# A change to a kernel

A Trainium2 kernel in raw Bass. Each change is traced through the code before it is run; then its result is given, and at the end why.

## The inputs

From the reference program:

~~~python
kernel_name = 'mk_flamingo_gated_d1_seqx_r8_84c938'
~~~

The reference program's inputs, by name, type and shape:

~~~text
x: float32 [32, 128, 128]
ctx_1024: float32 [32, 128, 128]
g_xattn: float32 [1]
g_ffn: float32 [1]
L0_xattn_W_qkv: float32 [128, 384]
L0_xattn_b_qkv: float32 [384]
L0_xattn_W_out: float32 [128, 128]
L0_xattn_b_out: float32 [128]
L0_ffn_Wg: float32 [128, 8]
L0_ffn_W1: float32 [8, 128, 512]
L0_ffn_b1: float32 [8, 512]
L0_ffn_W2: float32 [8, 512, 128]
L0_ffn_b2: float32 [8, 128]
~~~

## The kernel

This version passes the check below. Parts that the changes do not touch are left out, as marked.

~~~python
import struct
from contextlib import ExitStack
import concourse.bass as bass
from concourse import mybir
F32 = mybir.dt.float32
BF16 = mybir.dt.bfloat16
U32 = mybir.dt.uint32
ALU = mybir.AluOpType
ACT = mybir.ActivationFunctionType
AX = mybir.AxisListType
P = 128
GB = 4
# ... lines 13 to 17 left out
def flamingo_kernel(nc, x, ctx_in, g_xattn, g_ffn, w_qkv, b_qkv, w_out, b_out, wg, w1, b1, w2, b2, consts, out):
    B, L, D = x.shape
    E, _, F = w1.shape
    T = B * L
    CAP = -(-T // E)
    DE = D + E
    HEADS = 16
    HD = D // HEADS
    HV = 32
    SCALE = float(HD) ** -0.5
    NG = B // GB
    GT = GB * L
    SLOTS = len(Q_PARTS)
    HALF = P // 2
    HH = HEADS // 2
    KR = HALF - 2
    FC = F // P
    ET = CAP // P
    NONE = 2 * T
    FIRST, LAST = -8, 4 * (NG - 1) + 11
    assert L == P and D == P and CAP == 4 * P and F == 4 * P and E == 8
    with ExitStack() as ctx:
        def sb(name, shape, dt=F32):
            return ctx.enter_context(nc.sbuf_tensor(name, shape, dt))
        def ps(name, banks=2):
            return ctx.enter_context(nc.psum_tensor(name, [P, banks, 512], F32))
        def sem(name):
            return ctx.enter_context(nc.semaphore(name))
        def sem2(name):
            return [sem(name + "0"), sem(name + "1")]
        rec_dram = nc.dram_tensor("rec_dram", (T, REC), F32).ap()
        S = ps("S")
        TS = ps("TS")
        O = ps("O", 1)
        M = ps("M", 1)
        X = ps("X")
        cst = sb("cst", [P, 2 * P + GB * E + B])
        ident = cst[:, 0:P]
# ... lines 56 to 58 left out
        ones_b = sb("ones_b", [P, P], BF16)
# ... lines 60 to 63 left out
        bq_s = sb("bq_s", [P, 1])
        bv = sb("bv", [P, D])
        wout = sb("wout", [P, D])
        wout_g = sb("wout_g", [P, DE])
# ... lines 68 to 73 stand in the diff
        gains = sb("gains", [P, 2])
        tg = sb("tg", [P, 2])
        pool_c = sb("pool_c", [P, 3, GB])
        zeros = sb("zeros", [P, REC])
# ... lines 78 to 81 left out
        cT = [sb(f"cT{i}", [P, GT]) for i in range(2)]
# ... lines 83 to 93 left out
        qp = [sb(f"qp{i}", [P, HH, GT], BF16) for i in range(3)]
        kp = [sb(f"kp{i}", [P, HH, GT], BF16) for i in range(3)]
        vals = [sb(f"vals{i}", [P, GB, HEADS, HV]) for i in range(2)]
# ... lines 97 to 108 left out
        rec = [sb(f"rec{i}", [P, GB, D + DE]) for i in range(3)]
        lmax = sb("lmax", [P, GB])
        ldif = sb("ldif", [P, GB, E])
        lexp = sb("lexp", [P, GB, E])
        lsum = sb("lsum", [P, GB])
# ... lines 114 to 124 stand in the diff
        w2s = [sb(f"w2s{i}", [P, FC, D]) for i in range(2)]
        b1_all = sb("b1_all", [P, E, FC])
        b2_all = sb("b2_all", [P, E, D])
# ... lines 128 to 131 left out
        xeT = [sb(f"xeT{i}", [P, CAP]) for i in range(2)]
# ... lines 133 to 137 left out
        s_cst, s_wqkv, s_bias, s_late = sem("s_cst"), sem("s_wqkv"), sem("s_bias"), sem("s_late")
        s_zero, s_vset, s_tanh, s_pset, s_gain = sem("s_zero"), sem("s_vset"), sem("s_tanh"), sem("s_pset"), sem("s_gain")
        x_in = [sem(f"x_in{i}") for i in range(NG)]
        c_in, m_in = sem2("c_in"), sem2("m_in")
        q_in, k_in = [sem(f"q_in{i}") for i in range(3)], [sem(f"k_in{i}") for i in range(3)]
        x1_out = [sem(f"x1_out{i}") for i in range(3)]
        sent = [sem(f"sent{i}") for i in range(3)]
        p_cT, p_xT, p_q, p_k, p_v = sem("p_cT"), sem("p_xT"), sem("p_q"), sem("p_k"), sem("p_v")
        g_zero = sem("g_zero")
        g_vals, a_pad, v_pad, g_pad = sem("g_vals"), sem("a_pad"), sem("v_pad"), sem("g_pad")
        p_back, a_O = sem("p_back"), sem("a_O")
        p_S, p_m, p_T, p_O, p_oT, p_at = sem("p_S"), sem("p_m"), sem("p_T"), sem("p_O"), sem("p_oT"), sem("p_at")
        p_xl, p_pos, p_wm, p_wT, p_wl = sem("p_xl"), sem("p_pos"), sem("p_wm"), sem("p_wT"), sem("p_wl")
# ... lines 151 to 162 stand in the diff
        g_fence, a_qf, a_kf = sem("g_fence"), sem("a_qf"), sem("a_kf")
        q_rest, k_rest = sem("q_rest"), sem("k_rest")
        w1_in, w2_in, xe_in, xr_in, fin_out = sem2("w1_in"), sem2("w2_in"), sem2("xe_in"), sem2("xr_in"), sem2("fin_out")
        b12_in, v_b1 = sem("b12_in"), sem("v_b1")
        p_eT, p_H, p_Y = sem("p_eT"), sem("p_H"), sem("p_Y")
        a_eT, a_H, v_H, v_gate2, v_tok, v_res, v_fin = (sem("a_eT"), sem("a_H"), sem("v_H"), sem("v_gate2"), sem("v_tok"),
                                                        sem("v_res"), sem("v_fin"))
# ... lines 170 to 174 left out
        def is_batch(n):
            return 0 <= n < B
        def is_group(g):
            return 0 <= g < NG
        BATCH_TASKS = ("m", "at", "back", "oT")
        def x_tasks(c):
            j, g = c % GB, c // GB
            first = {1: ("v", g), 2: ("cT", g + 2), 3: ("k", g + 2)}.get(j)
            third = {0: ("xl", g), 1: ("pos", g - 2)}.get(j)
            if g + 2 == 0:
                first, third = (first, ("k", 0)) if j == 2 else (None if j == 3 else first, third)
            second = {2: ("xT", g + 2), 3: ("q", g + 2)}.get(j)
# ... lines 187 to 189 left out
            ok = lambda t: t is not None and (is_batch(t[1]) if t[0] in BATCH_TASKS else is_group(t[1]))
            return [[t for t in bank if ok(t)] for bank in (bank0, bank1, bank2)]
        before = {}
        for bank in range(3):
            last = None
            for c in range(FIRST, LAST + 1):
# ... lines 196 to 202 stand in the diff
        oT_out = M[:, 0, 2 * L:3 * L]
        o_out = O[:, 0, 0:2 * L]
        def bank_free(eng, name, idx):
            t = before[(name, idx)]
            if t is not None:
                eng.wait_ge(emptied[t[0]], t[1] + 1)
        def split(eng, ops, side, H):
# ... lines 210 to 214 left out
            ops.tensor_tensor(rest[side][:], full[side][:], first, ALU.subtract)
            ops.tensor_tensor(parts[side][p][:, 1, :], full[side][:], first, ALU.subtract).then_inc((q_rest, k_rest)[side], 1)
            eng.wait_ge((q_rest, k_rest)[side], H + 1)
            ops.tensor_tensor(parts[side][p][:, 2, :], rest[side][:], parts[side][p][:, 1, :],
                              ALU.subtract).then_inc((q_split, k_split)[side], 1)
# ... lines 220 to 225 stand in the diff
        block = ctx.enter_context(nc.Block())
        @block.sync
        def _(sp):
# ... lines 229 to 232 left out
            for i in range(2):
                for a in range(2):
                    at = i * D + a * HALF
                    sp.dma_start(bqk[a * HALF:(a + 1) * HALF, i:i + 1],
                                 b_qkv[at:at + HALF].rearrange("(h d o) -> d h o", d=HD, o=1),
                                 allow_slow_non_contiguous=True).then_inc(s_bias, 16)
            sp.dma_start(gains[:, 0:1], g_xattn.rearrange("(a n) -> a n", a=1).broadcast_to([P, 1])).then_inc(s_gain, 16)
            sp.dma_start(gains[:, 1:2], g_ffn.rearrange("(a n) -> a n", a=1).broadcast_to([P, 1])).then_inc(s_gain, 16)
# ... lines 241 to 244 left out
            def late_loads():
                sp.dma_start(wg_sb[:], wg).then_inc(s_wg, 16)
                sp.dma_start(x_sb[:, GB:2 * GB, 0:D], x_v[:, GB:2 * GB, :]).then_inc(x_in[1], 16)
                sp.dma_start(bv[:], b_qkv[2 * D:3 * D].rearrange("(a n) -> a n", a=1).broadcast_to([P, D])).then_inc(s_late, 16)
                sp.dma_start(bout[:], b_out.rearrange("(a n) -> a n", a=1).broadcast_to([P, D])).then_inc(s_late, 16)
                sp.dma_start(wout[:], w_out).then_inc(s_late, 16)
# ... lines 251 to 274 left out
            def step(c):
                j, g = c % GB, c // GB
                loads, stores = j == 0 and is_group(g + 2), j == 0 and is_group(g - 2)
                if is_batch(c - 1):
# ... lines 279 to 281 left out
                    for i in range(2):
                        sp.wait_ge((a_m, v_m)[i], c)
                        sp.dma_start(qp[G % 3][KR + i:P:HALF, :, t0:t0 + L], mrow[p][:, i, :]).then_inc(m_in[p], 16)
# ... lines 285 to 290 left out
                if stores:
                    sp.wait_ge(v_x1, GB * (g - 2) + GB)
                    sl = bass.ds((g - 2) * GB, GB)
                    sp.dma_start(out_v[:, sl, :], rec[(g - 2) % 3][:, :, D:2 * D]).then_inc(x1_out[(g - 2) % 3], 16)
# ... lines 295 to 303 left out
                if c == B + 2:
# ... lines 305 to 309 left out
                    sp.dma_start(b2_all[:], b2.rearrange("(a e) n -> a (e n)", a=1).broadcast_to([P, E * D])).then_inc(b12_in, 16)
# ... lines 311 to 315 left out
            for p in range(3):
                sp.wait_ge(sent[p], zeros_sent(p) + 16 * GB * len(range(p, NG, 3)))
# ... lines 318 to 333 left out
            for p in range(3):
                sp.wait_ge(x1_out[p], 16 * len(range(p, NG, 3)))
# ... lines 336 to 338 left out
        def _(pe):
            def group_task(name, idx):
                bank_free(pe, name, idx)
                if name == "cT":
                    pe.wait_ge(c_in[idx % 2], 16 * (idx // 2) + 16)
                    if idx == 0:
                        pe.wait_ge(s_cst, 16)
                    for k in range(GB):
                        mm = nc.tensor.transpose(X[:, 1, k * L:(k + 1) * L], c_sb[idx % 2][:, k, :], ident)
                    mm.then_inc(p_cT, 1)
                elif name == "xT":
                    pe.wait_ge(a_xn, idx + 1)
                    for k in range(GB):
                        mm = nc.tensor.transpose(X[:, 0, k * L:(k + 1) * L], xn[:, k, :], ident)
                    mm.then_inc(p_xT, 1)
                elif name == "k":
                    pe.wait_ge(a_cT, idx + 1)
                    if idx == 0:
                        pe.wait_ge(s_vset, 1)
                    nc.tensor.matmul(X[:, 1, :], wk_dh[:], cT[idx % 2][:], start=True, stop=True).then_inc(p_k, 1)
                elif name == "q":
                    pe.wait_ge(a_xT, idx + 1)
                    nc.tensor.matmul(X[:, 0, :], wq_dh[:], xnT[idx % 2][:], start=True, stop=True).then_inc(p_q, 1)
                elif name == "v":
                    for k in range(GB):
                        mm = nc.tensor.matmul(X[:, 1, k * L:(k + 1) * L], cT[idx % 2][:, k * L:(k + 1) * L],
                                              wqkv[:, 2 * D:3 * D], start=True, stop=True)
                    mm.then_inc(p_v, 1)
                elif name == "xl":
                    if idx == 0:
                        pe.wait_ge(v_wgc, 1)
                    for k in range(GB):
                        mm = nc.tensor.matmul(X[:, 1, k * E:(k + 1) * E], xnT[idx % 2][:, k * L:(k + 1) * L], wg_c[:],
                                              start=True, stop=True)
# ... lines 373 to 384 stand in the diff
                if u == 0 and n % GB == 0:
                    pe.wait_ge(q_in[b], 16 * SLOTS * (n // GB // 3 + 1))
                    pe.wait_ge(k_in[b], 16 * SLOTS * (n // GB // 3 + 1))
                for a in range(2):
                    rows = slice(a * HALF, a * HALF + KR)
                    if 2 * n + u >= 1:
                        pe.wait_ge(v_red, 2 * (2 * n + u) - 1 + a)
                    for i in range(4):
                        h = 4 * u + i
                        mm = nc.tensor.matmul(S[:, a, i * L:(i + 1) * L], qp[b][rows, h, t0:t0 + L], kp[b][rows, h, t0:t0 + L],
                                              start=True, stop=True)
                    mm.then_inc(p_S, 1)
            def shifted(n, u):
# ... lines 398 to 400 left out
                for a in range(2):
                    rows = slice(a * HALF, (a + 1) * HALF)
                    if 2 * n + u >= 1:
                        pe.wait_ge(a_exp, 2 * (2 * n + u) - 1 + a)
                    for i in range(4):
                        h = 4 * u + i
                        mm = nc.tensor.matmul(TS[:, a, i * L:(i + 1) * L], kp[b][rows, h, t0:t0 + L], qp[b][rows, h, t0:t0 + L],
                                              start=True, stop=True)
                    mm.then_inc(p_T, 1)
            def values(n, u, a):
                G, k = n // GB, n % GB
# ... lines 412 to 418 stand in the diff
                        pe.wait_ge(v_wl, 1)
                for i in range(4):
                    h = 8 * a + 4 * u + i
                    mm = nc.tensor.matmul(o_out[i * HV:(i + 1) * HV, u * L:(u + 1) * L], vals[G % 2][:, k, h, :],
                                          prob[n % 2][:, h * L:(h + 1) * L], start=(a == 0), stop=(a == 1))
                if u == 1 and a == 1:
                    mm.then_inc(p_O, 1)
            def step(c):
# ... lines 427 to 429 left out
                at_q = {0: [t for t in groups if t[0] in ("v", "cT") or t[0] == "k" and j == 3], 1: [],
                        2: [t for t in groups if t[0] in ("xT", "q", "xl") or t[0] == "k" and j == 2],
                        3: [t for t in groups if t[0] == "pos"]}
                if is_batch(c):
                    scores(c, 0)
                if is_batch(c - 2):
                    shifted(c - 2, 0)
                if is_batch(c - 1):
                    bank_free(pe, "m", c - 1)
                    pe.wait_ge(v_red, 4 * c)
                    nc.tensor.transpose(m_out, negm[(c - 1) % 2][:], ident).then_inc(p_m, 1)
                for t in at_q[0]:
                    group_task(t[0], t[1])
                if is_batch(c - 5):
                    bank_free(pe, "at", c - 5)
                    pe.wait_ge(a_oT, c - 4)
# ... lines 446 to 459 stand in the diff
                    shifted(c - 2, 1)
                for t in at_q[2]:
# ... lines 462 to 482 stand in the diff
                    pe.wait_ge(v_wT, 1)
                    nc.tensor.matmul(O[:, 0, 0:E], outT[:, 0, :], wg_c[:], start=True, stop=True)
                    nc.tensor.matmul(O[:, 0, E:2 * E], outT[:, 1, :], wg_c[:], start=True, stop=True).then_inc(p_wl, 1)
            run_steps(step)
            def turn(e):
# ... lines 488 to 490 left out
                for t in range(ET):
                    mm = nc.tensor.transpose(S[:, e % 2, t * P:(t + 1) * P], xe[e % 2][:, t, 0:D], ident)
                mm.then_inc(p_eT, 1)
            def hidden(e):
                pe.wait_ge(a_eT, e + 1)
                pe.wait_ge(w1_in[e % 2], 16 * (e // 2) + 16)
                for f in range(FC):
                    if e >= 1:
                        pe.wait_ge(a_H if f % 2 == 0 else v_H, 2 * (e - 1) + f // 2 + 1)
                    bank = (TS[:, 0, :], O[:, 0, :], TS[:, 1, :], M[:, 0, :])[f]
                    nc.tensor.matmul(bank, w1s[e % 2][:, f * P:(f + 1) * P], xeT[e % 2][:], start=True, stop=True).then_inc(p_H, 1)
            def outputs(e):
# ... lines 503 to 505 left out
                for h in range(2):
                    if e >= 1:
                        pe.wait_ge(v_fin, 2 * (e - 1) + h + 1)
                    for i in range(ET // 2):
                        t = h * (ET // 2) + i
                        for f in range(FC):
                            mm = nc.tensor.matmul(X[:, h, i * P:(i + 1) * P], hid[e % 2][:, f, t * P:(t + 1) * P],
                                                  w2s[e % 2][:, f, :], start=(f == 0), stop=(f == FC - 1))
                    mm.then_inc(p_Y, 1)
            pe.wait_ge(w1_in[0], 16)
            pe.wait_ge(v_red, 4 * B)
            for _ in range(6):
                nc.tensor.matmul(S[:, 1, :], ident, w1s[0][:], start=True, stop=True)
# ... lines 519 to 532 left out
        def _(act):
            def proj(side, H):
# ... lines 535 to 537 left out
                bias = bq_s[:, 0:1] if side == 0 else bqk[:, 1:2]
                nc.scalar.activation(full[side][:], X[:, side, :], ACT.Identity, bias=bias,
                                     scale=(SCALE, 1.0)[side]).then_inc((a_qf, a_kf)[side], 1)
            def first_part(side, H):
                act.wait_ge((a_qf, a_kf)[side], H + 1)
                if H >= 2:
                    act.wait_ge((q_in, k_in)[side][(H - 2) % 3], 16 * SLOTS * ((H - 2) // 3 + 1))
                nc.scalar.activation(parts[side][H % 2][:, 0, :], full[side][:], ACT.Copy).then_inc((a_q, a_k)[side], 1)
            def normed1(H, ks):
                if ks[0] == 0:
                    act.wait_ge(g_nm, H + 1)
                    if H >= 1:
                        act.wait_ge(p_xT, H)
                for k in ks:
# ... lines 552 to 557 stand in the diff
                act.wait_ge(p_T, 2 * (2 * n + u) + a + 1)
                first = (2 * a + u) * 4 * L
                nc.scalar.activation(prob[n % 2][:, first:first + 4 * L], TS[:, a, :], ACT.Exp).then_inc(a_exp, 1)
            def step(c):
                j, g = c % GB, c // GB
                if is_batch(c - 4):
                    n = c - 4
                    act.wait_ge(p_O, n + 1)
                    if n >= 2:
                        act.wait_ge(p_back, n - 1)
                    nc.scalar.activation(oraw[n % 2][:], o_out, ACT.Copy).then_inc(a_O, 1)
                if is_batch(c - 2):
                    exps(c - 2, 0, 0)
                if is_batch(c - 1):
# ... lines 572 to 575 left out
                    nc.scalar.activation(mrow[n % 2][:, 0, :], m_out, ACT.Copy).then_inc(a_m, 1)
                if is_batch(c - 2):
                    exps(c - 2, 0, 1)
                if j == (2 if g + 2 else 1) and is_group(g + 2):
                    H = g + 2
                    act.wait_ge(p_cT, H + 1)
                    if H >= 2:
                        act.wait_ge(p_v, H - 1)
                    nc.scalar.activation(cT[H % 2][:], X[:, 1, :], ACT.Copy).then_inc(a_cT, 1)
                if c == -6:
                    act.wait_ge(s_bias, 64)
                if j == (3 if g + 2 else 2) and is_group(g + 2):
# ... lines 588 to 590 left out
                if j == 2 and is_group(g + 2) and g + 2 != 0:
                    normed1(g + 2, (2, 3)).then_inc(a_xn, 1)
                if c == -5:
                    act.wait_ge(s_vset, 2)
# ... lines 595 to 600 stand in the diff
                    exps(c - 2, 1, 0)
                    exps(c - 2, 1, 1)
                if j == 2 and is_group(g + 2):
                    H = g + 2
# ... lines 605 to 607 left out
                    nc.scalar.activation(xnT[H % 2][:], X[:, 0, :], ACT.Copy).then_inc(a_xT, 1)
                if j == 3 and is_group(g + 2):
                    proj(0, g + 2)
                if j == 3 and is_group(g + 2) and g + 2 != 0:
                    first_part(1, g + 2)
                if j == 3 and is_group(g + 2):
                    first_part(0, g + 2)
                if is_batch(c - 4):
# ... lines 616 to 619 left out
                    nc.scalar.activation(onT[n % 2][:], oT_out, ACT.Copy).then_inc(a_oT, 1)
                if j == 1 and g + 2 == 0:
                    normed1(0, (0, 1, 2, 3)).then_inc(a_xn, 1)
                elif c == -3:
                    normed1(1, (0, 1))
# ... lines 625 to 630 stand in the diff
            run_steps(step)
            def expert(e):
                p = e % 2
# ... lines 634 to 636 left out
                nc.scalar.activation(xeT[p][:], S[:, p, :], ACT.Copy).then_inc(a_eT, 1)
                for f in (0, 2):
# ... lines 639 to 641 left out
                    nc.scalar.activation(hid[p][:, f, :], TS[:, f // 2, :], ACT.Relu, bias=b1_act[p][:, 0, f:f + 1]).then_inc(a_H, 1)
                if e < E - 1:
                    load_b1(e + 1)
            def load_b1(e):
                nc.scalar.activation(b1_act[e % 2][:], b1_all[:, bass.ds(e, 1), :], ACT.Copy)
# ... lines 647 to 651 left out
        def _(dve):
            V = nc.vector
            def fence(i):
                return V.tensor_reduce(fence_v[:, i:i + 1], ident[:, 0:4], AX.X, ALU.max)
            def top(n, u):
                if n >= 2 and u == 0:
                    dve.wait_ge(p_m, n - 1)
                for a in range(2):
                    dve.wait_ge(p_S, 2 * (2 * n + u) + a + 1)
                    first = a * HH + 4 * u
                    V.tensor_reduce(negm[n % 2][:, first:first + 4], S[:, a, :].rearrange("p (h k) -> p h k", k=L),
                                    AX.X, ALU.max, negate=True).then_inc(v_red, 1)
# ... lines 664 to 670 stand in the diff
                    dve.wait_ge(v_on, n)
                V.reciprocal(rl[:].rearrange("p (a h) -> p a h", a=2), o[:, :, :, HD]).then_inc(v_rl, 1)
# ... lines 673 to 678 stand in the diff
                                         rl[:, a * HH:(a + 1) * HH].unsqueeze(2).broadcast_to([P, HH, HD]), ALU.mult)
                mm.then_inc(v_on, 1)
            def residual(n):
                dve.wait_ge(p_at, n + 1)
                dve.wait_ge(g_xb, n // GB + 1)
                G, row1 = n // GB, rec[n // GB % 3][:, n % GB, D:D + DE]
                if n % GB == 0 and G >= 3:
                    dve.wait_ge(sent[G % 3], zeros_sent(G % 3) + 16 * GB * (G // 3))
                    dve.wait_ge(x1_out[G % 3], 16 * (G // 3))
# ... lines 688 to 709 stand in the diff
            def x_logits(H):
                dve.wait_ge(p_xl, H + 1)
# ... lines 712 to 730 stand in the diff
                lgs = rec[G % 3][:, :, 2 * D:2 * D + E]
# ... lines 732 to 745 stand in the diff
                V.tensor_tensor(mask[:], iota, choice[:].unsqueeze(2).broadcast_to([P, GB, E]), ALU.is_equal).then_inc(v_mask, 1)
            PLACE = 2
            def positions(G):
                dve.wait_ge(p_pos, G + 1)
                V.tensor_tensor(at_e[:].rearrange("p k e -> p (k e)"), X[:, 1, 0:GB * E],
                                mask[:].rearrange("p k e -> p (k e)"), ALU.mult).then_inc(v_pos, 1)
            def place(G):
                def done(i):
                    dve.wait_ge(v_place, PLACE * G + i)
                dve.wait_ge(v_pos, G + 1)
                dve.wait_ge(a_lexp, G + 1)
# ... lines 757 to 763 stand in the diff
                V.tensor_tensor(slot[G % 3][:], base[:], over[:], ALU.add).then_inc(v_slot, 1)
            def place_last(G):
                def done(i):
                    dve.wait_ge(v_place, PLACE * G + i)
# ... lines 768 to 774 stand in the diff
                dve.wait_ge(a_lexp, G + 1)
                V.tensor_reduce(lsum[:], lexp[:], AX.X, ALU.add).then_inc(v_xn2, 1)
                dve.wait_ge(v_xn2, 1)
                V.reciprocal(rec[G % 3][:, :, 2 * D], lsum[:])
                dve.wait_ge(g_nm2, 1)
                for k in range(GB):
                    V.scalar_tensor_tensor(rec[G % 3][:, k, 0:D], rec[G % 3][:, k, D:2 * D], rs2[:, 1, k:k + 1],
                                           nm2[:, k:k + 1].broadcast_to([P, D]), ALU.mult, ALU.add).then_inc(v_last, 1)
            def ones_in(i):
                V.memset(kp[i][:].rearrange("p h n -> p (h n)").bitcast(F32), ONES_B).then_inc(v_pad, 1)
            def weights():
                dve.wait_ge(s_wqkv, 16)
                V.tensor_copy(wk_dh[:].rearrange("p (a d h) -> p a d h", a=2, d=HD),
                              wqkv[:, D:2 * D].rearrange("p (a h d) -> p a d h", a=2, d=HD))
                V.tensor_copy(wq_dh[:].rearrange("p (a d h) -> p a d h", a=2, d=HD),
                              wqkv[:, 0:D].rearrange("p (a h d) -> p a d h", a=2, d=HD)).then_inc(s_vset, 1)
            def step(c):
                j, g = c % GB, c // GB
                if j == 2 and is_group(g - 2):
                    positions(g - 2)
                if is_batch(c):
# ... lines 796 to 813 stand in the diff
                    x_logits(g)
                if j == 0 and is_group(g - 2):
                    route(g - 2)
                if j == 2 and is_group(g - 2) and g - 2 < NG - 1:
                    place(g - 2)
                if j == 2 and g - 2 == NG - 1:
                    place_last(NG - 1)
                if c == -6:
                    split(dve, V, 1, 0)
                    moments1(1)
# ... lines 824 to 826 left out
                if c == -8:
                    moments1(0)
                if j == 3 and is_group(g + 3) and g + 3 >= 2:
                    moments1(g + 3)
                    gathered1(g + 3)
                if c == -7:
                    dve.wait_ge(s_bias, 64)
                    V.tensor_scalar(bq_s[:], bqk[:, 0:1], SCALE, None, ALU.mult).then_inc(s_vset, 1)
# ... lines 835 to 837 left out
            for c in range(FIRST, LAST + 1):
                if c == -4:
                    ones_in(2)
# ... lines 841 to 847 stand in the diff
                    dve.wait_ge(s_late, 48)
                    dve.wait_ge(s_tanh, 1)
# ... lines 850 to 855 stand in the diff
                if c == 1:
                    dve.wait_ge(p_wl, 1)
                    V.tensor_copy(wout_g[:, D:DE], O[:, 0, 0:E])
                    V.tensor_copy(bout_g[:, D:DE], O[:, 0, E:2 * E]).then_inc(v_wl, 1)
            def relus(e):
                p = e % 2
                for f in (1, 3):
# ... lines 863 to 869 left out
                    V.tensor_scalar(hid[p][:, f, :], (O if f == 1 else M)[:, 0, :], b1_dve[p][:, 0, f:f + 1], 0.0, ALU.add, ALU.max).then_inc(v_H, 1)
            def load_b1(e):
                return V.tensor_copy(b1_dve[e % 2][:], b1_all[:, bass.ds(e, 1), :])
            def residual2(e):
# ... lines 874 to 877 left out
                V.tensor_scalar(gate2[p][:], xr[p][:, :, D], tg[:, 1:2], None, ALU.mult).then_inc(v_gate2, 1)
                V.tensor_scalar(tok[p][:], xr[p][:, :, D + 1], -1.0, float(NONE), ALU.mult, ALU.add).then_inc(v_tok, 1)
                dve.wait_ge(v_gate2, e + 1)
                for t in range(ET):
                    mm = V.scalar_tensor_tensor(fin[p][:, t, :], b2_all[:, e, :], gate2[p][:, t:t + 1],
                                                xr[p][:, t, 0:D], ALU.mult, ALU.add)
                mm.then_inc(v_res, 1)
            def finish(e, h):
# ... lines 886 to 888 left out
                for i in range(ET // 2):
                    t = h * (ET // 2) + i
                    mm = V.scalar_tensor_tensor(fin[p][:, t, :], X[:, h, i * P:(i + 1) * P], gate2[p][:, t:t + 1],
                                                fin[p][:, t, :], ALU.mult, ALU.add)
                mm.then_inc(v_fin, 1)
# ... lines 894 to 906 left out
        def _(pool):
            G_ = nc.gpsimd
            def fence():
                return G_.tensor_tensor(fence_p[:], pool_c[:, 0, 0:1], pool_c[:, 0, 0:1], ALU.add).then_inc(g_fence, 1)
            def root(H, mv, rs, ready, e):
                pool.wait_ge(ready, H + 1)
                G_.tensor_tensor(rs[:, 0, :], mv[:, :, 1], pool_c[:, 0, :], ALU.add).then_inc(e, 1)
                pool.wait_ge(e, H + 1)
                return G_.tensor_tensor(rs[:, 1, :], rs[:, 0, :], pool_c[:, 1, :], ALU.pow)
            def statistics1(H):
                pool.wait_ge(v_mv1, H + 1)
# ... lines 918 to 920 left out
                G_.tensor_tensor(neg1[:], mv1[:, :, 0], pool_c[:, 2, :], ALU.mult).then_inc(g_neg, 1)
                root(H, mv1, rs1, v_mv1, g_e1).then_inc(g_rs1, 1)
                pool.wait_ge(g_neg, H + 1)
                pool.wait_ge(g_rs1, H + 1)
                G_.tensor_tensor(nm1[:], neg1[:], rs1[:, 1, :], ALU.mult).then_inc(g_nm, 1)
                if H >= 2:
# ... lines 927 to 934 stand in the diff
                pool.wait_ge(v_mv2, G + 1)
                G_.tensor_tensor(neg2[:], mv2[:, :, 0], pool_c[:, 2, :], ALU.mult).then_inc(g_neg2, 1)
                root(G, mv2, rs2, v_mv2, g_e2).then_inc(g_rs2, 1)
                pool.wait_ge(g_neg2, 1)
                pool.wait_ge(g_rs2, G + 1)
                G_.tensor_tensor(nm2[:], neg2[:], rs2[:, 1, :], ALU.mult).then_inc(g_nm2, 1)
                scaled(G)
            def norm2(G):
                to, spread = rec[G % 3][:, :, 0:D], [P, GB, D]
                if G >= 1:
                    pool.wait_ge(g_ldif, G)
                root(G, mv2, rs2, v_mv2, g_e2).then_inc(g_rs2, 1)
                scaled(G)
                G_.tensor_tensor(to, rec[G % 3][:, :, D:2 * D], mv2[:, :, 0:1].broadcast_to(spread), ALU.subtract).then_inc(g_sub2, 1)
                pool.wait_ge(g_rs2, G + 1)
                pool.wait_ge(g_sub2, G + 1)
                G_.tensor_tensor(to, to, rs2[:, 1, :].unsqueeze(2).broadcast_to(spread), ALU.mult).then_inc(g_xn2, 1)
            def scatter(G, k):
                p = G % 3
                if k == 0:
# ... lines 955 to 957 left out
                    if G < NG - 1:
                        pool.wait_ge(g_xn2, G + 1)
                    pool.wait_ge(v_slot, G + 1)
                    if G == NG - 1:
                        pool.wait_ge(g_fence, NG - 1)
                    fence()
                if G == NG - 1:
                    pool.wait_ge(v_last, k + 1)
                G_.indirect_dma_start(rec_dram, bass.IndirectOffsetOnAxis(slot[p][:, k:k + 1], 0), rec[p][:, k, 0:REC], None,
                                      bounds_check=T - 1, oob_is_err=False).then_inc(sent[p], 16)
            def step(c):
                j, g = c % GB, c // GB
                if j == 0 and is_group(g + 2) and g + 2 >= 2:
                    statistics1(g + 2)
                if j == 0 and is_group(g - 2):
                    if g - 2 < NG - 1:
# ... lines 974 to 978 left out
                if c == -7:
                    for i in (1, 2):
                        G_.memset(qp[i][:].rearrange("p h n -> p (h n)").bitcast(F32), 0.0).then_inc(g_pad, 1)
                for i in ((c - 1,) if 0 <= c - 1 < ZEROED else ()):
# ... lines 983 to 988 stand in the diff
                    pool.wait_ge(v_xl, H + 1)
                    if H == 0:
                        pool.wait_ge(v_wl, 1)
                    rows = x_sb[:, H * GB:(H + 1) * GB, :]
                    G_.tensor_tensor(rows, rows, bout_g[:].unsqueeze(1).broadcast_to([P, GB, DE]), ALU.add).then_inc(g_xb, 1)
                if j == 3 and is_group(g + 2) and g + 2 != 0:
                    split(pool, G_, 1, g + 2)
                if j < 3 and is_group(g - 3) and g - 3 < NG - 2:
                    pool.wait_ge(v_x1, min(c - 4, B))
                    scatter(g - 3, j + 1)
                if j >= 2 and g - 2 == NG - 2:
                    for k in range(GB // 2):
                        scatter(NG - 2, (j - 2) * (GB // 2) + k)
                elif j == 3 and g - 2 == NG - 1:
                    for k in range(GB):
                        scatter(NG - 1, k)
                elif j == 3 and is_group(g - 2):
                    scatter(g - 2, 0)
            def zero_records(i):
                pool.dma_start(rec_dram[i * (T // ZEROED):(i + 1) * (T // ZEROED), :].rearrange("(p a) c -> p a c", p=P),
                               zeros[:].unsqueeze(1).broadcast_to([P, T // P // ZEROED, REC])).then_inc(sent[i % 3], 16)
            G_.memset(mean_w[:], 1.0 / D).then_inc(g_mean, 1)
            G_.memset(pool_c[:, 0, :], EPS)
            G_.memset(pool_c[:, 2, :], -1.0)
            G_.memset(pool_c[:, 1, :], -0.5).then_inc(s_pset, 1)
            G_.memset(zeros[:], 0.0).then_inc(s_zero, 1)
            pool.wait_ge(s_zero, 1)
            for i in range(2):
                G_.memset(vals[i][:], 0.0).then_inc(g_zero, 1)
            pool.wait_ge(g_zero, 2)
            for i in range(2):
                for a in range(2):
                    one = a * (HV // 2) + HD
                    G_.memset(vals[i][:, :, a * HH:(a + 1) * HH, one:one + 1], 1.0).then_inc(g_vals, 1)
            pool.wait_ge(s_pset, 1)
            run_steps(step)
            def rows_out(e, h):
                p = e % 2
                pool.wait_ge(v_fin, 2 * e + h + 1)
                if h == 0:
                    pool.wait_ge(v_tok, e + 1)
                    pool.wait_ge(g_fence, NG + e)
                    fence()
                for i in range(ET // 2):
                    t = h * (ET // 2) + i
                    G_.indirect_dma_start(out_rows, bass.IndirectOffsetOnAxis(tok[p][:, t:t + 1], 0), fin[p][:, t, :], None,
                                          bounds_check=T - 1, oob_is_err=False).then_inc(fin_out[p], 16)
            for p in range(3):
                pool.wait_ge(x1_out[p], 16 * len(range(p, NG, 3)))
# ... lines 1038 to 1064 left out
~~~

## The check

Each version is built for the chip and then run in the instruction-level simulator with its race detector on. The run must end, and the outputs must be finite and agree with the reference within bounds. A version can fail by a data race, a semaphore race, a deadlock, NaN or inf, wrong values, a read of memory that it has not written, or a refusal by the build. The simulator fills memory that was never written with NaN and refuses most reads of bytes that still belong to an earlier tile.

## Change 1, to the kernel above

~~~diff
--- before.py
+++ after.py
@@ -68,6 +68,7 @@
         bout = sb("bout", [P, D])
         bout_g = sb("bout_g", [P, DE])
         outT = sb("outT", [P, 2, P])
+        bvT = sb("bvT", [P, P])
         wg_sb = sb("wg_sb", [P, E])
         wg_c = sb("wg_c", [P, E])
         mean_w = sb("mean_w", [P, P])
@@ -114,11 +115,11 @@
         cand = sb("cand", [P, GB, E])
         choice = sb("choice", [P, GB])
         mask = sb("mask", [P, GB, E], BF16)
-        seen = sb("seen", [P, E], BF16)
-        seen_g = sb("seen_g", [P, E])
+        seen = sb("seen", [P, GB, E], BF16)
         at_e = sb("at_e", [P, GB, E])
         loc = sb("loc", [P, GB])
         over = sb("over", [P, GB])
+        none_c = sb("none_c", [P, GB])
         base = sb("base", [P, GB])
         slot = [sb(f"slot{i}", [P, GB], U32) for i in range(3)]
         w1s = [sb(f"w1s{i}", [P, F]) for i in range(2)]
@@ -151,12 +152,14 @@
         a_cT, a_xT, a_q, a_k, a_m = sem("a_cT"), sem("a_xT"), sem("a_q"), sem("a_k"), sem("a_m")
         a_exp, a_oT, a_lexp = sem("a_exp"), sem("a_oT"), sem("a_lexp")
         g_neg2, g_nm2, v_xn2, v_last = sem("g_neg2"), sem("g_nm2"), sem("v_xn2"), sem("v_last")
+        p_bvT, v_bvT, p_bvo, v_bvo, a_v = sem("p_bvT"), sem("v_bvT"), sem("p_bvo"), sem("v_bvo"), sem("a_v")
+        v_seen0, g_seen = sem("v_seen0"), sem("g_seen")
         s_wg, g_mean, v_wgc, v_wT, v_wl, v_xl, g_sd, g_sub2, g_neg, g_nm, g_ldif = (sem("s_wg"), sem("g_mean"), sem("v_wgc"), sem("v_wT"), sem("v_wl"),
                                                              sem("v_xl"), sem("g_sd"), sem("g_sub2"), sem("g_neg"), sem("g_nm"), sem("g_ldif"))
-        v_st1, v_mv1, v_v, v_red, v_m = (sem("v_st1"), sem("v_mv1"), sem("v_v"), sem("v_red"), sem("v_m"))
+        v_st1, v_mv1, v_red, v_m = (sem("v_st1"), sem("v_mv1"), sem("v_red"), sem("v_m"))
         a_xn = sem("a_xn")
         v_rl, v_on, v_x1, v_st2, v_mv2, g_xn2 = sem("v_rl"), sem("v_on"), sem("v_x1"), sem("v_st2"), sem("v_mv2"), sem("g_xn2")
-        v_lraw, v_route, v_mask, v_pos, v_place, v_slot = (sem("v_lraw"), sem("v_route"), sem("v_mask"),
+        g_lraw, v_route, v_mask, v_pos, v_place, v_slot = (sem("g_lraw"), sem("v_route"), sem("v_mask"),
                                                                 sem("v_pos"), sem("v_place"), sem("v_slot"))
         g_e1, g_rs1, g_e2, g_rs2, g_xb, q_split, k_split = (sem("g_e1"), sem("g_rs1"), sem("g_e2"), sem("g_rs2"), sem("g_xb"),
                                                            sem("q_split"), sem("k_split"))
@@ -196,7 +199,7 @@
                 for t in x_tasks(c)[bank]:
                     before[t] = last
                     last = t
-        emptied = {"v": v_v, "cT": a_cT, "k": a_kf, "xl": v_xl, "pos": v_pos, "xT": a_xT, "q": a_qf,
+        emptied = {"v": a_v, "cT": a_cT, "k": a_kf, "xl": v_xl, "pos": v_pos, "xT": a_xT, "q": a_qf,
                    "m": v_m, "at": v_x1, "back": v_on, "oT": a_oT}
         m_out = M[0:HEADS, 0, 0:P]
         back_out = M[:, 0, 0:2 * L]
@@ -220,6 +223,7 @@
         ZEROED = 8
         def zeros_sent(p):
             return 16 * len(range(p, ZEROED, 3))
+        ROUTE = 4
         def run_steps(step_fn):
             for c in range(FIRST, LAST + 1):
                 step_fn(c)
@@ -373,12 +377,15 @@
                     mm.then_inc(p_xl, 1)
                 elif name == "pos":
                     pe.wait_ge(v_mask, idx + 1)
+                    if idx >= 1:
+                        pe.wait_ge(g_seen, idx)
                     nc.tensor.matmul(X[:, 1, 0:GB * E], before_b[:], mask[:].rearrange("p k e -> p (k e)"), start=True, stop=False)
                     for k in range(GB - 1):
                         nc.tensor.matmul(X[:, 1, (k + 1) * E:GB * E], ones_b[:],
                                          mask[:, k:k + 1, :].broadcast_to([P, GB - 1 - k, E]), start=False, stop=False)
-                    mm = nc.tensor.matmul(X[:, 1, 0:GB * E], ones_b[:], seen[:].unsqueeze(1).broadcast_to([P, GB, E]),
-                                          start=False, stop=True)
+                    for k in range(GB):
+                        mm = nc.tensor.matmul(X[:, 1, 0:GB * E], ones_b[:], seen[:, k:k + 1, :].broadcast_to([P, GB, E]),
+                                              start=False, stop=(k == GB - 1))
                     mm.then_inc(p_pos, 1)
             def scores(n, u):
                 b, t0 = n // GB % 3, (n % GB) * L
@@ -412,7 +419,7 @@
                 pe.wait_ge(a_exp, 2 * (2 * n + u) + a + 1)
                 if u == 0 and a == 0:
                     if k == 0:
-                        pe.wait_ge(v_v, G + 1)
+                        pe.wait_ge(a_v, G + 1)
                     if n >= 1:
                         pe.wait_ge(a_O, n)
                     else:
@@ -446,14 +453,13 @@
                     nc.tensor.matmul(X[:, 0, 0:DE], onT[(c - 5) % 2][:], wout_g[:], start=True, stop=True).then_inc(p_at, 1)
                 if is_batch(c - 3):
                     values(c - 3, 0, 0)
+                    values(c - 3, 0, 1)
                 if is_batch(c - 4):
                     bank_free(pe, "back", c - 4)
                     pe.wait_ge(a_O, c - 3)
                     for u in range(2):
                         mm = nc.tensor.transpose(back_out[:, u * L:(u + 1) * L], oraw[(c - 4) % 2][:, u * L:(u + 1) * L], ident)
                     mm.then_inc(p_back, 1)
-                if is_batch(c - 3):
-                    values(c - 3, 0, 1)
                 if is_batch(c):
                     scores(c, 1)
                 if is_batch(c - 2):
@@ -462,21 +468,27 @@
                     group_task(t[0], t[1])
                 if is_batch(c - 3):
                     values(c - 3, 1, 0)
+                    values(c - 3, 1, 1)
                 for t in at_q[3]:
                     group_task(t[0], t[1])
                 if is_batch(c - 4):
                     bank_free(pe, "oT", c - 4)
                     pe.wait_ge(v_on, c - 3)
                     nc.tensor.transpose(oT_out, on[(c - 4) % 2][:], ident).then_inc(p_oT, 1)
-                if is_batch(c - 3):
-                    values(c - 3, 1, 1)
                 if c == -6:
                     pe.wait_ge(s_wg, 16)
                     pe.wait_ge(g_mean, 1)
                     nc.tensor.matmul(O[:, 0, 0:E], mean_w[:], wg_sb[:], start=True, stop=True).then_inc(p_wm, 1)
+                if c == -2:
+                    pe.wait_ge(s_late, 48)
+                    pe.wait_ge(v_wgc, 1)
+                    nc.tensor.transpose(O[:, 0, 0:P], bv[:], ident).then_inc(p_bvT, 1)
+                if c == -1:
+                    pe.wait_ge(s_vset, 3)
+                    pe.wait_ge(v_bvT, 1)
+                    nc.tensor.matmul(O[:, 0, P:2 * P], bvT[:], wout_g[:, 0:D], start=True, stop=True).then_inc(p_bvo, 1)
                 if c == 0:
-                    pe.wait_ge(s_vset, 3)
-                    pe.wait_ge(v_wgc, 1)
+                    pe.wait_ge(v_bvo, 1)
                     nc.tensor.transpose(O[:, 0, 0:P], wout_g[:, 0:D], ident)
                     nc.tensor.transpose(O[:, 0, P:2 * P], bout_g[:, 0:D], ident).then_inc(p_wT, 1)
                 if c == 1:
@@ -552,6 +564,17 @@
                     row = x_sb[:, H * GB + k, 0:D]
                     mm = nc.scalar.activation(xn[:, k, :], row, ACT.Identity, bias=nm1[:, k:k + 1], scale=rs1[:, 1, k:k + 1])
                 return mm
+            def value_rows(G):
+                act.wait_ge(p_v, G + 1)
+                if G == 0:
+                    act.wait_ge(g_vals, 4)
+                if G >= 2:
+                    act.wait_ge(p_O, GB * (G - 2) + GB)
+                for a in range(2):
+                    to = vals[G % 2][:, :, a * HH:(a + 1) * HH, a * (HV // 2):a * (HV // 2) + HD]
+                    val = X[:, 1, :].rearrange("p (k h d) -> p k h d", k=GB, d=HD)[:, :, a * HH:(a + 1) * HH, :]
+                    mm = nc.scalar.activation(to, val, ACT.Copy)
+                mm.then_inc(a_v, 1)
             def exps(n, u, a):
                 if n >= 2 and u == 0 and a == 0:
                     act.wait_ge(p_O, n - 1)
@@ -595,6 +618,8 @@
                 if c == -4:
                     act.wait_ge(s_gain, 32)
                     nc.scalar.activation(tg[:], gains[:], ACT.Tanh).then_inc(s_tanh, 1)
+                if j == 1 and is_group(g):
+                    value_rows(g)
                 if j == 1 and is_group(g + 2) and g + 2 >= 2:
                     normed1(g + 2, (0, 1))
                 if is_batch(c - 2):
@@ -625,6 +650,7 @@
                 if j == 1 and is_group(g - 2):
                     G = g - 2
                     act.wait_ge(g_ldif, G + 1)
+                    act.wait_ge(v_route, ROUTE * G + 2)
                     nc.scalar.activation(rec[G % 3][:, :, 2 * D + 1], token_code[:, G * GB:(G + 1) * GB], ACT.Copy)
                     nc.scalar.activation(lexp[:], ldif[:], ACT.Exp).then_inc(a_lexp, 1)
             nc.scalar.memzero(qp[0][:]).then_inc(a_pad, 1)
@@ -664,7 +690,7 @@
             def lower_part(n):
                 dve.wait_ge(a_m, n + 1)
                 V.tensor_tensor(mrow[n % 2][:, 1, :], m_out, mrow[n % 2][:, 0, :], ALU.subtract).then_inc(v_m, 1)
-            def normalise(n):
+            def normalise(n, G):
                 o = back_out.rearrange("p (h a v) -> p a h v", a=2, v=HV // 2)
                 dve.wait_ge(p_back, n + 1)
                 if n >= 1:
@@ -673,6 +699,8 @@
                 dve.wait_ge(v_rl, n + 1)
                 if n >= 2:
                     dve.wait_ge(p_oT, n - 1)
+                if G is not None:
+                    moments2_ready(G)
                 for a in range(2):
                     mm = V.tensor_tensor(on[n % 2][:, a * HALF:(a + 1) * HALF].rearrange("p (h d) -> p h d", d=HD),
                                          o[:, a, :, 0:HD],
@@ -688,22 +716,31 @@
                 V.tensor_tensor(row1, X[:, 0, 0:DE], x_sb[:, n, :], ALU.add).then_inc(v_x1, 1)
                 dve.wait_ge(v_x1, n + 1)
                 V.bn_stats(st2[:, n % GB, :], row1[:, 0:D]).then_inc(v_st2, 1)
-            def moments2(G):
+            def moments2_ready(G):
                 dve.wait_ge(v_st2, GB * G + GB)
                 if G >= 1:
                     dve.wait_ge(g_xn2, G)
+            def moments2(G):
+                if G == NG - 1:
+                    moments2_ready(G)
+                    fence(1)
                 for k in range(GB):
                     mm = V.bn_aggr(mv2[:, k, :], st2[:, k, :])
                 mm.then_inc(v_mv2, 1)
-            def moments1(H):
+            def moments1_ready(H):
                 if H >= 1:
                     dve.wait_ge(a_xn, H)
                 dve.wait_ge(x_in[H], 16)
+            def moments1(H):
+                if H <= 2:
+                    moments1_ready(H)
+                    fence(2)
                 for k in range(GB):
                     mm = V.bn_stats(st1[:, k, :], x_sb[:, H * GB + k, 0:D])
                 mm.then_inc(v_st1, 1)
             def gathered1(H):
                 dve.wait_ge(v_st1, H + 1)
+                fence(4)
                 for k in range(GB):
                     mm = V.bn_aggr(mv1[:, k, :], st1[:, k, :])
                 mm.then_inc(v_mv1, 1)
@@ -712,19 +749,6 @@
                 dve.wait_ge(g_sd, H + 1)
                 V.tensor_tensor(x_sb[:, H * GB:(H + 1) * GB, D:DE], X[:, 1, 0:GB * E].rearrange("p (k e) -> p k e", e=E),
                                 sd1[H % 2][:].unsqueeze(2).broadcast_to([P, GB, E]), ALU.mult).then_inc(v_xl, 1)
-            def value_rows(G):
-                dve.wait_ge(p_v, G + 1)
-                if G == 0:
-                    dve.wait_ge(g_vals, 4)
-                if G >= 2:
-                    dve.wait_ge(p_O, GB * (G - 2) + GB)
-                for a in range(2):
-                    to = vals[G % 2][:, :, a * HH:(a + 1) * HH, a * (HV // 2):a * (HV // 2) + HD]
-                    val = X[:, 1, :].rearrange("p (k h d) -> p k h d", k=GB, d=HD)[:, :, a * HH:(a + 1) * HH, :]
-                    bias = bv[:, a * HALF:(a + 1) * HALF].rearrange("p (h d) -> p h d", d=HD)
-                    mm = V.tensor_tensor(to, val, bias.unsqueeze(1).broadcast_to([P, GB, HH, HD]), ALU.add)
-                mm.then_inc(v_v, 1)
-            ROUTE = 4
             def route(G):
                 def done(i):
                     dve.wait_ge(v_route, ROUTE * G + i)
@@ -732,14 +756,13 @@
                 dve.wait_ge(v_x1, GB * G + GB)
                 if G >= 1:
                     dve.wait_ge(v_slot, G)
+                    dve.wait_ge(g_seen, G)
+                    dve.wait_ge(g_ldif, G)
                 V.tensor_reduce(lmax[:], lgs, AX.X, ALU.max).then_inc(v_route, 1)
-                V.tensor_reduce(seen_g[:], mask[:].rearrange("p k e -> p e k"), AX.X, ALU.add)
                 done(1)
                 V.tensor_tensor(cand[:], lgs, lmax[:].unsqueeze(2).broadcast_to([P, GB, E]), ALU.is_lt).then_inc(v_route, 1)
-                V.tensor_tensor(ldif[:], lgs, lmax[:].unsqueeze(2).broadcast_to([P, GB, E]), ALU.subtract).then_inc(v_lraw, 1)
                 done(2)
                 V.scalar_tensor_tensor(cand[:], cand[:], float(E), iota, ALU.mult, ALU.add).then_inc(v_route, 1)
-                V.tensor_tensor(seen[:], seen[:], seen_g[:], ALU.add)
                 done(3)
                 V.tensor_reduce(choice[:], cand[:], AX.X, ALU.min).then_inc(v_route, 1)
                 done(4)
@@ -757,7 +780,7 @@
                 V.tensor_reduce(loc[:], at_e[:], AX.X, ALU.add)
                 V.tensor_reduce(lsum[:], lexp[:], AX.X, ALU.add).then_inc(v_place, 1)
                 done(1)
-                V.tensor_scalar(over[:], loc[:], float(CAP), float(NONE), ALU.is_ge, ALU.mult)
+                V.scalar_tensor_tensor(over[:], loc[:], float(CAP), none_c[:], ALU.is_ge, ALU.mult)
                 V.scalar_tensor_tensor(base[:], choice[:], float(CAP), loc[:], ALU.mult, ALU.add).then_inc(v_place, 1)
                 V.reciprocal(rec[G % 3][:, :, 2 * D], lsum[:])
                 done(2)
@@ -768,7 +791,7 @@
                 dve.wait_ge(v_pos, G + 1)
                 V.tensor_reduce(loc[:], at_e[:], AX.X, ALU.add).then_inc(v_place, 1)
                 done(1)
-                V.tensor_scalar(over[:], loc[:], float(CAP), float(NONE), ALU.is_ge, ALU.mult)
+                V.scalar_tensor_tensor(over[:], loc[:], float(CAP), none_c[:], ALU.is_ge, ALU.mult)
                 V.scalar_tensor_tensor(base[:], choice[:], float(CAP), loc[:], ALU.mult, ALU.add).then_inc(v_place, 1)
                 done(2)
                 V.tensor_tensor(slot[G % 3][:], base[:], over[:], ALU.add).then_inc(v_slot, 1)
@@ -796,18 +819,18 @@
                     top(c, 0)
                 if is_batch(c - 1):
                     lower_part(c - 1)
-                if j == 1 and is_group(g):
-                    value_rows(g)
                 if is_batch(c - 5):
                     residual(c - 5)
                 if is_batch(c - 4):
-                    normalise(c - 4)
+                    normalise(c - 4, g - 2 if j == 0 and is_group(g - 2) else None)
                 if j == 0 and is_group(g - 2):
                     moments2(g - 2)
                 if c == -7:
                     gathered1(0)
                 if c == -7:
                     weights()
+                if j == 3 and 2 < g + 3 < NG:
+                    moments1_ready(g + 3)
                 if is_batch(c):
                     top(c, 1)
                 if j == 0 and is_group(g):
@@ -841,7 +864,8 @@
                     V.tensor_copy(before_b[:], cst[:, P:2 * P])
                     V.memset(ones_b[:], 1.0)
                     V.memset(mask[:], 0.0)
-                    V.memset(seen[:], 0.0)
+                    V.memset(none_c[:], float(NONE))
+                    V.memset(seen[:], 0.0).then_inc(v_seen0, 1)
                     dve.wait_ge(p_wm, 1)
                     dve.wait_ge(s_wg, 16)
                     V.tensor_tensor(wg_c[:], wg_sb[:], O[:, 0, 0:E], ALU.subtract).then_inc(v_wgc, 1)
@@ -850,6 +874,13 @@
                     V.tensor_scalar(wout_g[:, 0:D], wout[:], tg[:, 0:1], None, ALU.mult)
                     V.tensor_scalar(bout_g[:, 0:D], bout[:], tg[:, 0:1], None, ALU.mult).then_inc(s_vset, 1)
                 step(c)
+                if c == -2:
+                    dve.wait_ge(p_bvT, 1)
+                    V.tensor_copy(bvT[:], O[:, 0, 0:P]).then_inc(v_bvT, 1)
+                if c == -1:
+                    dve.wait_ge(p_bvo, 1)
+                    dve.wait_ge(s_vset, 3)
+                    V.tensor_tensor(bout_g[:, 0:D], O[:, 0, P:2 * P], bout_g[:, 0:D], ALU.add).then_inc(v_bvo, 1)
                 if c == 0:
                     dve.wait_ge(p_wT, 1)
                     V.tensor_copy(outT[:].rearrange("p i n -> p (i n)"), O[:, 0, 0:2 * P]).then_inc(v_wT, 1)
@@ -927,8 +958,13 @@
                     pool.wait_ge(v_xl, H - 1)
                 G_.tensor_tensor(sd1[H % 2][:], rs1[:, 0, :], rs1[:, 1, :], ALU.mult).then_inc(g_sd, 1)
             def scaled(G):
-                pool.wait_ge(v_lraw, G + 1)
+                pool.wait_ge(v_route, ROUTE * G + 1)
+                if G >= 1:
+                    pool.wait_ge(a_lexp, G)
+                G_.tensor_tensor(ldif[:], rec[G % 3][:, :, 2 * D:2 * D + E], lmax[:].unsqueeze(2).broadcast_to([P, GB, E]),
+                                 ALU.subtract).then_inc(g_lraw, 1)
                 pool.wait_ge(g_rs2, G + 1)
+                pool.wait_ge(g_lraw, G + 1)
                 G_.tensor_tensor(ldif[:], ldif[:], rs2[:, 1, :].unsqueeze(2).broadcast_to([P, GB, E]), ALU.mult).then_inc(g_ldif, 1)
             def statistics2(G):
                 pool.wait_ge(g_ldif, G)
@@ -983,6 +1019,11 @@
                     zero_records(i)
                 if j == 1 and is_group(g + 1) and g + 1 != 0:
                     split(pool, G_, 0, g + 1)
+                if j == 2 and is_group(g - 2) and g - 2 < NG - 1:
+                    pool.wait_ge(p_pos, g - 1)
+                    if g == 2:
+                        pool.wait_ge(v_seen0, 1)
+                    G_.tensor_tensor(seen[:], seen[:], mask[:], ALU.add).then_inc(g_seen, 1)
                 if j == 2 and is_group(g):
                     H = g
                     pool.wait_ge(a_xn, H + 1)
~~~

### Trace

1. The hunks in order.
 - New SBUF: `bvT`, `none_c`; `seen` becomes [P, GB, E]; `seen_g` goes.
 - Semaphores: `p_bvT, v_bvT, p_bvo, v_bvo, a_v, v_seen0, g_seen` come; `v_v` goes; `v_lraw` becomes `g_lraw`.
 - `emptied["v"]` becomes `a_v`; `ROUTE` moves outward.
 - PE: `pos` sums four `seen` blocks; `values` halves move earlier; bank O takes a bias transpose at c=-2 and a matmul at c=-1.
 - ACT: gains `value_rows` and a `v_route` wait.
 - DVE: `moments1`/`moments2` waits move and fences come; `value_rows`, the `seen` sums and the `ldif` subtract leave; `over` uses `none_c`; bias copies come.
 - Pool: takes the `ldif` subtract and the `seen` add.

2. Bias fold. Normalised attention weights sum to one, so adding `bv` to values equals adding `bv` after normalising, hence `bv @ wout_g` in the output bias. `bv` is broadcast over partitions, so `bvT[d, p] = bv[d]`, and the matmul with `lhsT=bvT` gives that product on every row. `on` is in natural (a, h, d) order, matching `bv`. The arithmetic holds.

3. Bank O at the start. PE at c=-6 writes O[0:E], DVE reads it and increments `v_wgc`; PE at c=-2 waits `v_wgc` and `s_late` 48. DVE copies after `p_bvT`; PE at c=-1 waits `v_bvT` before O[P:2P]; DVE reads after `p_bvo`; PE at c=0 waits `v_bvo`. The PSUM page of the Trainium skill makes two engines in one bank and quadrant a collision, and each handover here has a wait. `values(0,...)` still waits `v_wl`.

4. Is `wout_g` complete, and does the removed c=0 wait on `s_vset` 3 leave a gap? PE waits it at c=-1 on the same queue. The third increment comes in the c=-4 DVE block before `step(-4)`. DVE then waits 3 itself before adding into `bout_g[:, 0:D]`. PE's c=0 transpose waits `v_bvo`, and Pool reads `bout_g` after `v_wl`, which follows. Closed by `v_bvo`.

5. Start-up cycle? DVE stops at the end of c=-2 for PE's c=-2, which needs `v_wgc` (DVE c=-4) and earlier ACT work. At c=-1 it stops for `p_bvo`, after PE's k and q tasks of group 1, which need ACT's `a_cT`, `a_xT` and bank releases. DVE's `moments1(2)` there needs `a_xn` 2, from ACT at c=-2. No edge returns to later DVE work.

6. `value_rows` on ACT. It keeps `p_v` G+1, `g_vals` 4, and `p_O` 4(G-2)+4. For G=0 it runs at c=1, where PE issues `v` in `at_q[0]`, before `shifted(c-2, 1)`; ACT's later `exps(c-2, 1, ...)` follow in the same order. For G=2 (c=9), `p_O` 4 comes from batch 3 at PE c=6. PE `values` at c=4G+3 waits `a_v` G+1; the next bank-1 task waits `a_v` through `emptied`. ScalarE may read PSUM and write SBUF. No consumer is left on `v_v`.

7. Reordered `values`. Order stays (0,0), (0,1), (1,0), (1,1). The start of u=1 clears bits in the bank only after u=0 has closed. The exps needed, of batch c-3, were issued by ACT at c-1. `p_O` still rides on the last.

8. `seen` on Pool. At c=4G+10 it waits `p_pos` G+1, so PE has finished with mask and seen; for G=0 it also waits `v_seen0`. `pos` G+1 waits `g_seen` G+1, and `route(G+1)` waits `g_seen` G+1 before rewriting `mask`. Pool's next read-modify-write is ordered through `p_pos`, whose PE task waited `g_seen`. Updates run for G = 0 to NG-2, giving NG-1 increments, exactly what `pos` NG-1 asks. Each partition count is a small integer, exact in bf16, and the four blocks total the old sum.

9. Can Pool's `p_pos` wait close a cycle? `pos` G is at PE c=4G+9 and needs `v_mask` from DVE c=4G+8 and `g_seen` G from Pool c=4G+6. All precede Pool's c=4G+10. Closed.

10. `ldif` on Pool. `scaled(G)` waits `v_route` 4G+1, so `lmax` and `rec` logits are ready; `a_lexp` G frees `ldif`; `g_lraw` orders the in-place multiply. `route(G)` waits `g_ldif` G before overwriting `lmax`. ACT writes rec column 2D+1, a logit column: Pool's read is closed by `g_ldif`, DVE's last read by the new `v_route` 4G+2. DVE's write of column 2D waits `a_lexp`. DVE route 4G+1 needs only Pool work of earlier steps, so no cycle.

11. `over`: (loc >= CAP) * `none_c`, the same values as before; `none_c` is set at c=-4, long before.

12. Moved waits. `normalise` receives G at j=0; `residual(c-5)` for batch 4G+3 is issued before it, so `v_st2` 4G+4 is reachable. For the last group c-4 = B is no batch, and `moments2` waits itself. `moments1_ready` covers H >= 3 at j=3; H <= 2 waits inside. At H=3 (c=3) `a_xn` 3 comes from ACT at c=2. Every H is covered once.

13. Fences read `ident[:, 0:4]` and write `fence_v`. `fence(2)` runs first at c=-8, after only `x_in[0]` among the printed waits. Could `cst` still be loading? Its first printed guarantee on DVE is transitive, via `a_kf` at c=-6. DVE's lines 835 to 837, just before the loop, and the width of `fence_v` are left out, so neither an `s_cst` wait nor its absence is shown. Repeated writes to one column lie between `v_st1` self-waits, so those are ordered.

14. Every shared buffer that changed engines has a wait in both directions, and no cycle appears. The riskiest printed access is Pool's update of `seen`, which reads `mask`, closed by `p_pos` and `g_seen`. The early `fence(2)` read of `ident` remains the one point the printed lines do not settle, a possible data race. The forecast is a pass.

Verdict before the run: it passes the check (chance of passing: 72 in 100).

### Result

The version passed the check. It also gave the right result on a Trainium2 chip.

## Why change 1 passed

A near version failed with a data race:

~~~text
RaceCondition: Single-core race (core 0)
WRITE(rec1) without proper synchronization with prior op READ(rec1) which is DVE instruction #547, but this WRITE is only synchronized with DVE instructions through #546.
Prior Instruction I-5523 : DVE TensorTensor wait:S[v_route]>=29 out=[dt.float32@cand_set:[[32, 128], [1, 32]]] in=[dt.float32@rec1_set+256:[[1056, 128], [264, 4], [1, 8]], dt.float32@lmax_set:[[4, 128], [1, 4], [0, 8]]] op=AluOpType.is_lt  update:S[v_route]++1
Current Instruction I-4320 : ACT Activation wait:S[g_ldif]>=8 out=[dt.float32@rec1_set+257:[[1056, 128], [264, 4]]] in=[dt.float32@cst_set+316:[[320, 128], [1, 4]], 0, 1, 0] func=ActivationFunctionType.Copy 
~~~

From that version to this one:

~~~diff
--- before.py
+++ after.py
@@ -651,4 +651,5 @@
                     G = g - 2
                     act.wait_ge(g_ldif, G + 1)
+                    act.wait_ge(v_route, ROUTE * G + 2)
                     nc.scalar.activation(rec[G % 3][:, :, 2 * D + 1], token_code[:, G * GB:(G + 1) * GB], ACT.Copy)
                     nc.scalar.activation(lexp[:], ldif[:], ACT.Exp).then_inc(a_lexp, 1)
~~~

The fragile place is column `2 * D + 1` of `rec[G % 3]`. It is one of the eight logit columns, and ACT overwrites it with `token_code`. Three operations on two other engines read those logits first: Pool's subtract into `ldif`, DVE's `lmax` reduce, and DVE's `is_lt` compare.

`g_ldif` covers Pool's read and the reduce, since `scaled` waits `pool.wait_ge(v_route, ROUTE * G + 1)`. It does not cover the compare, whose own increment takes `v_route` to `ROUTE * G + 2`.

The near version lacks only `act.wait_ge(v_route, ROUTE * G + 2)`, and its message names that pair. The compare waits `v_route` 29 = 4·7+1, so G = 7 and the buffer is `rec1`. The ACT copy waits only `g_ldif` 8 and writes offset 257, inside the logits 256 to 263. It is ordered through DVE #546, while the read is #547.

Before change 1, DVE did the `ldif` subtract itself, after the compare, and incremented `v_lraw`. Pool waited on that, so `g_ldif` carried the compare too. Moving the subtract to Pool removed that cover, and the new wait restores it.

The deciding rule, from the code and the message: a wait covers a read only if its increment comes from that read or from work that is itself ordered after that read.

The trace in hindsight. Step 10 decided it: it identified "a logit column" and closed Pool's read with `g_ldif` and DVE's last read with `v_route` 4G+2, the latter being the pair of the near version's message.

Step 13 rests on left-out lines. It calls the guarantee via `a_kf` at c=-6 printed, but a wait on `a_kf` inside `split` would stand in left-out lines; the first printed DVE wait that follows PE's `s_cst` wait is `a_xn` 1 in `moments1(1)` at c=-6, through ACT's wait on `p_cT` 1. It also leans on the lines before the DVE loop. The pass settles, for the simulator's race check, its doubt about `fence(2)` reading `ident` at c=-8; the printed lines still do not show what orders it against the `cst` load. The right chip result shows one correct outcome, not that ordering.

To carry over. When an operation moves to another engine, list every other read that its old completion increment covered by queue order. Check that each later overwriter of those bytes waits for the last of those reads, not only for the one the moved operation needs.
